# A change to a kernel

A Trainium2 kernel in Tile for eight cores. Each change is traced through the code before it is run; then its result is given, and at the end why.

## The inputs

From the reference program:

~~~python
kernel_name = 'mk_adaln_d1_jaxref_r8_79fd5a'
_drawn_inputs = setup_float32
def setup_float32(seed: int=0):
    np.random.seed(seed)
    _w = jnp.asarray
    def _L0_attn_setup():
        import jax, jax.numpy as jnp
        import numpy as np
        B, S, E = (2, 256, 128)
        H, W_SIZE = (16, 128)
        D = E // H
        key = jax.random.key(0)
        ks = jax.random.split(key, 7)
        std = 1.0 / np.sqrt(E)
        return {'x': jax.random.normal(ks[0], (B, S, E), dtype=jnp.float32), 'Wq': jax.random.normal(ks[1], (E, E), dtype=jnp.float32) * std, 'bq': jax.random.normal(ks[2], (E,), dtype=jnp.float32) * std, 'Wk': jax.random.normal(ks[3], (E, E), dtype=jnp.float32) * std, 'bk': jax.random.normal(ks[4], (E,), dtype=jnp.float32) * std, 'Wv': jax.random.normal(ks[5], (E, E), dtype=jnp.float32) * std, 'bv': jax.random.normal(ks[6], (E,), dtype=jnp.float32) * std}
    _L0_attn_in = _L0_attn_setup()
    def _L0_ffn_setup():
        import jax, jax.numpy as jnp
        import numpy as np
        D_MODEL = 128
        N_EXPERTS = 8
        TOP_K = 2
        FFN_HIDDEN = 4 * D_MODEL
        key = jax.random.key(0)
        ks = jax.random.split(key, 6)
        def xavier(k, shape):
            fan_in, fan_out = (shape[-2], shape[-1])
            lim = jnp.sqrt(6.0 / (fan_in + fan_out))
            return jax.random.uniform(k, shape, jnp.float32, -lim, lim)
        x = jax.random.normal(ks[0], (4, 256, D_MODEL), jnp.float32)
        w_gate = xavier(ks[1], (N_EXPERTS, D_MODEL))
        W1 = xavier(ks[2], (N_EXPERTS, D_MODEL, FFN_HIDDEN))
        b1 = jnp.zeros((N_EXPERTS, FFN_HIDDEN), jnp.float32)
        W2 = xavier(ks[3], (N_EXPERTS, FFN_HIDDEN, D_MODEL))
        b2 = jnp.zeros((N_EXPERTS, D_MODEL), jnp.float32)
        return {'x': x, 'w_gate': w_gate, 'W1': W1, 'b1': b1, 'W2': W2, 'b2': b2}
    _L0_ffn_in = _L0_ffn_setup()
    _L0_c = _w((lambda *s: np.random.randn(*s).astype(np.float32) * 0.05)(32, 128))
    _L0_wmod = _w((lambda *s: np.random.randn(*s).astype(np.float32) * 0.05)(128, 6 * 128) * 128 ** (-0.5))
    _d = {'L0_attn_x': _L0_attn_in['x'], 'L0_attn_Wq': _L0_attn_in['Wq'], 'L0_attn_bq': _L0_attn_in['bq'], 'L0_attn_Wk': _L0_attn_in['Wk'], 'L0_attn_bk': _L0_attn_in['bk'], 'L0_attn_Wv': _L0_attn_in['Wv'], 'L0_attn_bv': _L0_attn_in['bv'], 'L0_ffn_w_gate': _L0_ffn_in['w_gate'], 'L0_ffn_W1': _L0_ffn_in['W1'], 'L0_ffn_b1': _L0_ffn_in['b1'], 'L0_ffn_W2': _L0_ffn_in['W2'], 'L0_ffn_b2': _L0_ffn_in['b2'], 'L0_c': _L0_c, 'L0_wmod': _L0_wmod}
    _x0 = _d['L0_attn_x']
    _d['L0_attn_x'] = jax.random.normal(jax.random.fold_in(jax.random.key(0), 1), (32, 256, 128), dtype=_x0.dtype)
    del _x0
    return _d
def setup_float32(seed=0):
    import zlib
    import numpy as np
    out = dict(_drawn_inputs(seed))
    spreads = {'L0_ffn_b1': (0.0, 0.764), 'L0_ffn_b2': (0.0, 0.611)}
    factors = {'L0_attn_bq': 8.0, 'L0_attn_bk': 8.0, 'L0_attn_bv': 8.0}
    for name, (base, spread) in spreads.items():
        noise = np.random.default_rng([zlib.crc32(name.encode()), seed]).standard_normal(out[name].shape)
        drawn = base * np.exp(spread * noise) if base else spread * noise
        out[name] = jnp.asarray(drawn.astype(out[name].dtype))
    for name, factor in factors.items():
        out[name] = (out[name] * factor).astype(out[name].dtype)
    return out
def setup_inputs():
    return {k: jnp.asarray(v).astype(jnp.bfloat16) for k, v in setup_float32(0).items()}
~~~

## The kernel

This version passes the check below.

~~~python
import concourse.bass as bass
from concourse import mybir
from concourse.bass import MemoryType
F32 = mybir.dt.float32
BF16 = mybir.dt.bfloat16
I32 = mybir.dt.int32
ALU = mybir.AluOpType
ACTF = mybir.ActivationFunctionType
ENG = mybir.EngineType
AXX = mybir.AxisListType.X
NB = 4
S = 256
E = 128
H = 16
D = 8
NX = 8
HC = 4
SCALE = float(D) ** -0.5
LIMIT = 128
def input_shard_spec():
    shard = ("core_a", "core_b", "hbm")
    return {"L0_attn_x": (shard, None, None), "L0_c": (shard, None)}
def kernel(tc, ins, outs):
    nc = tc.nc
    x, out = ins["L0_attn_x"], outs[0]
    with (
        tc.sbuf_pool(name="const", bufs=1) as cp,
        tc.sbuf_pool(name="work", bufs=2) as wp,
        tc.sbuf_pool(name="probs", bufs=12) as pp,
        tc.sbuf_pool(name="gel", bufs=10) as gp,
        tc.tile_pool(name="dr", bufs=1, space=MemoryType.DRAM) as dp,
        tc.psum_pool(name="ps_s", bufs=3) as ps_s,
        tc.psum_pool(name="ps_o", bufs=1) as ps_o,
        tc.psum_pool(name="ps_t", bufs=1) as ps_t,
    ):
        xn = cp.tile([128, 2, NB, E], BF16, name="xn")
        xr = cp.tile([128, NB, 2, E], BF16, name="xr")
        c_sb = cp.tile([NB, E], BF16, name="c_sb")
        wq_sb = cp.tile([128, 3, E], BF16, name="wq_sb")
        wmod_sb = cp.tile([128, 6, E], BF16, name="wmod_sb")
        w1_sb = cp.tile([128, NX, 512], BF16, name="w1_sb")
        w2_sb = cp.tile([128, NX * HC, E], BF16, name="w2_sb")
        b1_sb = cp.tile([NX * HC, 128], BF16, name="b1_sb")
        b2_sb = cp.tile([NX, E], BF16, name="b2_sb")
        wg_sb = cp.tile([NX, E], BF16, name="wg_sb")
        bq16 = cp.tile([16, D], BF16, name="bq16")
        bk4 = cp.tile([4, 32], BF16, name="bk4")
        bv1 = cp.tile([1, E], BF16, name="bv1")
        xv = x.rearrange("b (i p) e -> i p b e", p=128)
        nc.sync.dma_start(out=xn[:, 0], in_=xv[0])
        nc.scalar.dma_start(out=c_sb[:], in_=ins["L0_c"][:, :])
        nc.scalar.dma_start(out=wmod_sb[:], in_=ins["L0_wmod"].rearrange("k (n e) -> k n e", n=6))
        for i, n, t in ((1, "k", bk4), (0, "q", bq16), (2, "v", bv1)):
            nc.sync.dma_start(out=t[:], in_=ins["L0_attn_b" + n].rearrange("(g d) -> g d", d=t.shape[1]))
            nc.sync.dma_start(out=wq_sb[:, i, :], in_=ins["L0_attn_W" + n][:, :])
        nc.sync.dma_start(out=xn[:, 1], in_=xv[1])
        nc.sync.dma_start(out=xr[:], in_=x.rearrange("b (p r) e -> p b r e", r=2))
        nc.sync.dma_start(out=wg_sb[:], in_=ins["L0_ffn_w_gate"][:, :])
        nc.sync.dma_start(out=b1_sb[:], in_=ins["L0_ffn_b1"].rearrange("e (h p) -> (e h) p", p=128))
        nc.sync.dma_start(out=b2_sb[:], in_=ins["L0_ffn_b2"][:, :])
        ident = cp.tile([128, 128], BF16, name="ident")
        nc.gpsimd.memset(ident[:], 0.0)
        nc.gpsimd.affine_select(out=ident[:], in_=ident[:], pattern=[[-1, 128]], compare_op=ALU.not_equal, fill=1.0, base=0, channel_multiplier=1)
        warm = cp.tile([128, 512], BF16, name="warm")
        nc.vector.memset(warm[:], 0.0)
        scr = cp.tile([128, 1], F32, name="scr")
        nc.scalar.activation(scr[:], warm[:, 0:1], ACTF.Exp)
        wqr = cp.tile([128, 16, 4, D], BF16, name="wqr")
        wkv = cp.tile([128, 2, E], BF16, name="wkv")
        e16 = cp.tile([16, 16, 64], BF16, name="e16")
        nc.vector.memset(e16[:], 0.0)
        nc.gpsimd.affine_select(out=e16[:], in_=e16[:], pattern=[[-1, 16], [0, 64]], compare_op=ALU.not_equal, fill=1.0, base=0, channel_multiplier=1)
        half8 = cp.tile([128, 8], F32, name="half8")
        nc.vector.memset(half8[:], -0.5)
        ones1 = cp.tile([128, 1], BF16, name="ones1")
        nc.vector.memset(ones1[:], 1.0)
        qT = cp.tile([128, S, H], BF16, name="qT")
        kT = cp.tile([128, S, H], BF16, name="kT")
        v_sb = [cp.tile([128, NB, 8, 2, 32], BF16, name="v_sb%d" % i) for i in range(2)]
        for t in v_sb:
            nc.vector.memset(t[:], 0.0)
            nc.vector.memset(t[:, :, :, :, 8:9], 1.0)
        ones_r = cp.tile([1, 128], BF16, name="ones_r")
        nc.vector.memset(ones_r[:], 1.0)
        mask4 = cp.tile([128, 4], F32, name="mask4")
        nc.vector.tensor_reduce(mask4[:], ident[:].rearrange("p (c g d) -> p g c d", c=4, d=D), mybir.AxisListType.XY, ALU.add)
        m01 = cp.tile([128, 2, S], F32, name="m01")
        ms = tc.manual_schedule(engines={ENG.PE, ENG.Activation, ENG.DVE, ENG.Pool})
        ms.__enter__()
        in_s = [True]
        def tps(dtype=F32, shape=(128, 512), name="t"):
            if in_s[0]:
                return ps_s.tile(list(shape), dtype, name=name, tag="s")
            return ps_t.tile(list(shape), dtype, name=name, tag="t")
        def dummy(n, ap):
            for _ in range(n):
                nc.tensor.matmul(ap, warm[:, 0:128], warm[:], start=True, stop=True)
        warm_ps = ps_o.tile([128, 512], F32, name="warm_ps", tag="o")
        dummy(5, warm_ps[:])
        pc = tps(BF16, (128, 8), name="p_c")
        nc.tensor.transpose(pc[:, 0:NB], c_sb[:], ident[0:NB, 0:NB])
        th_ = cp.tile([128, NB], F32, name="th_")
        nc.scalar.activation(th_[:], pc[:, 0:NB], ACTF.Tanh, scale=0.5)
        silu2 = cp.tile([128, NB], BF16, name="silu2")
        def stats2(srcs, tag):
            n = len(srcs)
            st = wp.tile([128, n, 6], F32, name="st", tag="st" + tag)
            mv = wp.tile([128, n, 2], F32, name="mv", tag="mv" + tag)
            rs = wp.tile([128, n], F32, name="rs", tag="rs" + tag)
            for i, s in enumerate(srcs):
                nc.vector.bn_stats(st[:, i, :], s)
            for i in range(n):
                nc.vector.bn_aggr(mv[:, i, :], st[:, i, :])
            nc.vector.tensor_scalar(rs[:], mv[:, :, 1], 1e-5, None, ALU.add)
            return mv, rs
        def rsqrt(rs):
            n = rs.shape[1]
            nc.gpsimd.tensor_tensor(rs[:], rs[:], half8[:, 0:n], ALU.pow)
        def weight_T(i):
            p = tps(BF16, (128, 128), name="p_w")
            nc.tensor.transpose(p[:], wq_sb[:, i, :], ident[:])
            return p
        dummy(3, warm_ps[:])
        pk = weight_T(1)
        nc.scalar.copy(wkv[:, 0], pk[:])
        pq = weight_T(0)
        nc.scalar.copy(wqr[:], pq[:].rearrange("p (g d) -> p g d", d=D)[:, :, None, :].to_broadcast([128, 16, 4, D]))
        ln0 = []
        for k in range(2):
            ln0.append(stats2([xn[:, 0, b, :] for b in (2 * k, 2 * k + 1)], "a%d" % k))
            rsqrt(ln0[k][1])
            if k == 0:
                nc.vector.scalar_tensor_tensor(silu2[:], th_[:], 1.0, pc[:, 0:NB], ALU.add, ALU.mult)
        pm = tps(F32, (128, 6, NB), name="pm")
        for n in range(6):
            nc.tensor.matmul(pm[:, n, :], wmod_sb[:, n, :], silu2[:], start=True, stop=True)
        dummy(2, warm_ps[:])
        mod = cp.tile([128, 6, NB], F32, name="mod")
        bsp = cp.tile([128, 16], F32, name="bsp")
        bkd = cp.tile([128, 4], F32, name="bkd")
        bqp = cp.tile([16, 16, D], BF16, name="bqp")
        bkp = cp.tile([4, 4, 32], BF16, name="bkp")
        def bias_pad():
            nc.vector.tensor_copy(bqp[:], bq16[:][:, None, :].to_broadcast([16, 16, D]))
            nc.vector.tensor_copy(bkp[:], bk4[:][:, None, :].to_broadcast([4, 4, 32]))
        def bias_setup():
            pbs = tps(F32, (128, 32), name="p_bs")
            nc.tensor.matmul(pbs[:, 0:4], bkp[:].rearrange("g c d -> g (c d)"), ident[0:4, 0:4], start=True, stop=True)
            nc.tensor.matmul(pbs[:, 16:32], bqp[:].rearrange("g c d -> g (c d)"), ident[0:16, 0:16], start=True, stop=True)
            nc.vector.tensor_copy(bkd[:], pbs[:, 0:4])
            nc.vector.tensor_copy(bsp[:], pbs[:, 16:32])
        def late_consts():
            nc.gpsimd.memset(m01[:], 1.0)
            nc.gpsimd.affine_select(out=m01[:], in_=m01[:], pattern=[[-1, 2], [1, S]], compare_op=ALU.is_ge, fill=0.0, base=128, channel_multiplier=-2)
            nc.gpsimd.affine_select(out=m01[:], in_=m01[:], pattern=[[1, 2], [-1, S]], compare_op=ALU.is_gt, fill=0.0, base=128, channel_multiplier=2)
        hT = cp.tile([128, NB, S], BF16, name="hT")
        def ln1_z(th, k, mv, rs):
            z = wp.tile([128, 2, E], BF16, name="z1", tag="z1%d" % k)
            for i in range(2):
                nc.vector.tensor_scalar(z[:, i, :], xn[:, th, 2 * k + i, :], mv[:, i, 0:1], rs[:, i : i + 1], ALU.subtract, ALU.mult)
            return z
        def ln1_T(z):
            p = tps(BF16, (128, 2, 128), name="p_z")
            for i in range(2):
                nc.tensor.transpose(p[:, i, :], z[:, i, :], ident[:])
            return p
        def ln1_evac(th, k, p, act):
            for i in range(2):
                b = 2 * k + i
                dst = hT[:, b, th * 128 : th * 128 + 128]
                if act:
                    nc.scalar.activation(dst, p[:, i, :], ACTF.Identity, scale=mod[:, 1, b : b + 1], bias=mod[:, 0, b : b + 1])
                else:
                    nc.vector.tensor_scalar(dst, p[:, i, :], mod[:, 1, b : b + 1], mod[:, 0, b : b + 1], ALU.mult, ALU.add)
        z0 = ln1_z(0, 0, *ln0[0])
        nc.vector.tensor_scalar(mod[:], pm[:], 0.5, None, ALU.mult)
        nc.vector.tensor_scalar(mod[:, 1::3, :], mod[:, 1::3, :], 1.0, None, ALU.add)
        bias_pad()
        z1 = ln1_z(0, 1, *ln0[1])
        in_s[0] = False
        warm_alt = ps_s.tile([128, 512], F32, name="warm_alt", tag="s")
        pq0 = [ps_t.tile([128, 8, 64], F32, name="p_q0", tag="t"), ps_o.tile([128, 8, 64], F32, name="p_q1", tag="o")]
        in_s[0] = True
        def rows(ch, q):
            if ch < 2:
                return hT[:, q, ch * 64 : ch * 64 + 64]
            return hT[:, 2 * (ch - 2) + q % 2, 128 + (q // 2) * 64 : 192 + (q // 2) * 64]
        def bias_mm(p, gh):
            for c in range(4):
                nc.tensor.matmul(p[32 * c : 32 * c + 32].rearrange("p g t -> p (g t)"), bqp[:, 0:4].rearrange("g c d -> g (c d)"), e16[:, gh * 8 : gh * 8 + 8, :].rearrange("p g t -> p (g t)"), start=True, stop=False)
        def q_mm(p, ch, gh, first):
            for gi in range(8):
                for q in range(4):
                    nc.tensor.matmul(p[32 * q : 32 * q + 32, gi, :], wqr[:, gh * 8 + gi].rearrange("p a d -> p (a d)"), rows(ch, q), start=first, stop=first or gi == 7)
        def q_out(p, ch, gh, act):
            dst = qT[:, ch * 64 : ch * 64 + 64, gh * 8 : gh * 8 + 8].rearrange("p t g -> p g t")
            if act:
                nc.scalar.copy(dst, p)
            else:
                nc.vector.tensor_tensor(dst, p, bsp[:, gh * 8 : gh * 8 + 8][:, :, None].to_broadcast([128, 8, 64]), ALU.add)
        def q_chunk(ch, gh):
            p = tps(F32, (128, 8, 64), name="p_q")
            q_mm(p, ch, gh, True)
            q_out(p[:], ch, gh, False)
        def k_chunk(ch):
            p = tps(F32, (128, 4, 64), name="p_k")
            for G in range(4):
                for q in range(4):
                    nc.tensor.matmul(p[32 * q : 32 * q + 32, G, :], wkv[:, 0, G * 32 : G * 32 + 32], rows(ch, q), start=True, stop=True)
            for G in range(4):
                nc.vector.scalar_tensor_tensor(
                    kT[:, ch * 64 : ch * 64 + 64, G * 4 : G * 4 + 4], p[:, G, :, None].to_broadcast([128, 64, 4]), bkd[:, G : G + 1],
                    mask4[:][:, None, :].to_broadcast([128, 64, 4]), ALU.add, ALU.mult)
        v_dr = [dp.tile([NB, 128, E], BF16, name="v_dr%d" % i) for i in range(2)]
        v_nat = [cp.tile([128, NB, E], BF16, name="v_nat%d" % i) for i in range(2)]
        def v_proj(th, act):
            p = tps(F32, (128, NB, E), name="p_v")
            nc.tensor.matmul(p[:], ones_r[:], bv1[:][:, None, :].to_broadcast([1, NB, E]), start=True, stop=False)
            for c in range(NB):
                nc.tensor.matmul(p[:, c, :], hT[:, c, th * 128 : th * 128 + 128], wkv[:, 1], start=False, stop=c == NB - 1)
            if act:
                nc.scalar.copy(v_nat[th][:], p[:])
            else:
                nc.vector.tensor_copy(v_nat[th][:], p[:])
            nc.sync.dma_start(out=v_dr[th][:].rearrange("c t e -> t c e"), in_=v_nat[th][:])
            nc.sync.dma_start(out=v_sb[th][:].rearrange("p c k j x -> p (c k j) x")[:, :, 0:D], in_=v_dr[th][:].rearrange("c (k t) (g d) -> (t g) (c k) d", t=8, d=D))
        at = cp.tile([128, NB, 2, E], F32, name="at")
        recs = cp.tile([128, 8, 16], F32, name="recs")
        x1 = cp.tile([128, NB, 2, E], F32, name="x1")
        h2T = cp.tile([128, NB, S], BF16, name="h2T")
        cw = cp.tile([128, NB, 2, NX], F32, name="cw")
        gates = cp.tile([128, 2, NB, E], F32, name="gates")
        qv = qT[:].rearrange("p t g -> p (t g)")
        kv = kT[:].rearrange("p t g -> p (t g)")
        one_reg = nc.gpsimd.to_reg(1.0)
        NS = 16
        st_ps, st_P, st_post = {}, {}, []
        def emit_qk(s):
            for u in (2 * s, 2 * s + 1):
                st_ps[u] = ps_s.tile([128, 2, 2, S], F32, name="s_ps", tag="s")
            for jb in range(2):
                for q in range(4):
                    nc.tensor.matmul(
                        st_ps[2 * s + q // 2][:, q % 2, jb, :],
                        kv[32 * q : 32 * q + 32, s * 256 + jb * 128 : s * 256 + jb * 128 + 128],
                        qv[32 * q : 32 * q + 32, s * 256 : s * 256 + 256],
                        start=True, stop=True,
                    )
        def emit_exp(u):
            P = pp.tile([128, 2, 2, S], BF16, name="P")
            st_P[u] = P
            nc.scalar.activation(P[:], st_ps.pop(u)[:], ACTF.Exp, scale=SCALE)
            nc.gpsimd.affine_select(out=P[:, :, 0, 128:256], in_=P[:, :, 0, 128:256], pattern=[[0, 2], [-1, 128]], compare_op=ALU.is_ge, fill=one_reg, base=0, channel_multiplier=1)
            nc.gpsimd.affine_select(out=P[:, :, 1, 0:128], in_=P[:, :, 1, 0:128], pattern=[[0, 2], [1, 128]], compare_op=ALU.is_gt, fill=one_reg, base=0, channel_multiplier=-1)
        def v_of(s, q, jb):
            if s < 8:
                return v_sb[0][:, q, s, jb, :]
            pr, k = (s - 8) // 4, s % 4
            return v_sb[1][:, 2 * pr + q % 2, 4 * (q // 2) + k, jb, :]
        oo_of, oT_of = {}, {}
        def emit_pv(s):
            if s % 2 == 0:
                oo_of[s // 2] = ps_o.tile([128, 512], F32, name="o_ps", tag="o")
            o = oo_of[s // 2]
            for jb in range(2):
                for q in range(4):
                    nc.tensor.matmul(o[32 * q : 32 * q + 32, 0:256], v_of(s, q, jb), st_P[2 * s + q // 2][:, q % 2, jb, :], start=(jb == 0), stop=(jb == 1))
            for u in (2 * s, 2 * s + 1):
                st_P.pop(u)
            oT = wp.tile([128, 256], BF16, name="oT")
            nc.vector.tensor_copy(oT[:], o[:, 0:256])
            oT_of[s] = oT
        sel9 = ident[:].rearrange("p (q x) -> p q x", q=4)[:, :, 0:9]
        def emit_t(s):
            oT, g = oT_of.pop(s), s // 2
            o = oo_of[g][:, 256:400].rearrange("p (t q r d) -> p t q r d", t=2, q=4, r=2)
            for r in range(2):
                nc.tensor.matmul(o[:, s % 2, :, r, :], oT[:, r::2], sel9, start=True, stop=True)
            if s % 2 == 0:
                return
            rec = recs[:, g].rearrange("p (t q r) -> p t q r", t=2, q=4)
            nc.vector.reciprocal(rec, o[:, :, :, :, 8])
            for t in range(2):
                h0 = s - 1 + t
                if s < 8:
                    dst = at[:, :, :, h0 * D : h0 * D + D].rearrange("p c r d -> p (c r) d")
                    src, rc, sh = o[:, t].rearrange("p q r d -> p (q r) d"), rec[:, t].rearrange("p q r -> p (q r)"), [128, 8, D]
                    nc.vector.tensor_tensor(dst, src[:, :, 0:8], rc[:, :, None].to_broadcast(sh), ALU.mult)
                else:
                    pr, k = (h0 - 8) // 4, h0 % 4
                    dst = at[:, 2 * pr : 2 * pr + 2, :, 64:128].rearrange("p c r (hh k d) -> p hh (c r) k d", hh=2, d=D)[:, :, :, k, :]
                    src, rc = o[:, t].rearrange("p (hh c) r d -> p hh (c r) d", hh=2), rec[:, t].rearrange("p (hh c) r -> p hh (c r)", hh=2)
                    nc.vector.tensor_tensor(dst, src[:, :, :, 0:8], rc[:, :, :, None].to_broadcast([128, 2, 4, D]), ALU.mult)
            if s % 4 == 3:
                if s < 8:
                    residual(slice(0, 4), slice((s // 4) * 32, (s // 4) * 32 + 32))
                else:
                    pr = (s - 8) // 4
                    residual(slice(2 * pr, 2 * pr + 2), slice(64, 128))
        def residual(bs, cols):
            n, nb = cols.stop - cols.start, bs.stop - bs.start
            nc.vector.tensor_tensor(x1[:, bs, :, cols], at[:, bs, :, cols], gates[:, 0, bs, cols][:, :, None, :].to_broadcast([128, nb, 2, n]), ALU.mult)
            nc.vector.tensor_tensor(x1[:, bs, :, cols], x1[:, bs, :, cols], xr[:, bs, :, cols], ALU.add)
        def guard(dst):
            rv = recs[:].rearrange("p g x -> p (g x)")
            g1 = wp.tile([128, 128], F32, name="g1_")
            nc.vector.tensor_scalar(g1[:], rv, 1e-30, None, ALU.is_ge)
            g2 = wp.tile([128, 128], F32, name="g2_")
            nc.vector.scalar_tensor_tensor(g2[:], rv, 1e20, g1[:], ALU.is_le, ALU.mult)
            nc.vector.tensor_reduce(dst, g2[:], AXX, ALU.min)
        def safe_attention():
            for s0, n in ((0, 8), (8, 4), (12, 4)):
                with tc.For_i(0, n, 1) as k:
                    qs = wp.tile([128, S], BF16, name="qs")
                    nc.vector.tensor_copy(qs[:], qv[:, bass.ds(k * 256 + s0 * 256, 256)])
                    ks = wp.tile([128, S], BF16, name="ks")
                    nc.vector.tensor_copy(ks[:], kv[:, bass.ds(k * 256 + s0 * 256, 256)])
                    for q in range(4):
                        if s0 == 0:
                            c, vv, h8 = q, v_sb[0][:, q : q + 1, bass.ds(k, 1)], k * 8
                        else:
                            c, hh = (s0 - 8) // 2 + q % 2, q // 2
                            vv, h8 = v_sb[1][:, c : c + 1, bass.ds(k + 4 * hh, 1)], k * 8 + (64 + 32 * hh)
                        vs = wp.tile([128, 1, 1, 2, 32], BF16, name="vs")
                        nc.vector.tensor_copy(vs[:], vv)
                        s = tps(F32, (128, 2, S), name="f_s")
                        for r in range(2):
                            nc.tensor.matmul(s[:, r, :], qs[32 * q : 32 * q + 32, r::2], ks[32 * q : 32 * q + 32, :], start=True, stop=True)
                        sm = wp.tile([128, 2, S], F32, name="f_sm")
                        nc.vector.tensor_tensor(sm[:], s[:], m01[:], ALU.mult)
                        nm = wp.tile([128, 2], F32, name="f_nm")
                        nc.vector.reduce_max(nm[:], sm[:], axis=AXX)
                        nc.vector.tensor_scalar(nm[:], nm[:], -SCALE, None, ALU.mult)
                        Pf = wp.tile([128, 2, S], BF16, name="f_P")
                        for r in range(2):
                            nc.scalar.activation(Pf[:, r, :], sm[:, r, :], ACTF.Exp, bias=nm[:, r : r + 1], scale=SCALE)
                        pt = tps(BF16, (128, 2, 2, 128), name="f_pt")
                        for r in range(2):
                            for jb in range(2):
                                nc.tensor.transpose(pt[:, r, jb, :], Pf[:, r, jb * 128 : jb * 128 + 128], ident[:])
                        PT = wp.tile([128, 2, 2, 128], BF16, name="f_PT")
                        nc.vector.tensor_copy(PT[:], pt[:])
                        po = tps(F32, (128, 2, 16), name="f_o")
                        for r in range(2):
                            for jb in range(2):
                                nc.tensor.matmul(po[:, r, 0:9], PT[:, r, jb, :], vs[:, 0, 0, jb, 0:9], start=(jb == 0), stop=(jb == 1))
                        fr = wp.tile([128, 2, 1], F32, name="f_r")
                        nc.vector.reciprocal(fr[:], po[:, :, 8:9])
                        nc.vector.tensor_tensor(at[:, c, :, bass.ds(h8, 8)], po[:, :, 0:8], fr[:].to_broadcast([128, 2, D]), ALU.mult)
        def post(pr):
            cs = (2 * pr, 2 * pr + 1)
            tiles = [(c, r) for c in cs for r in range(2)]
            mv, rs = stats2([x1[:, c, r, :] for c, r in tiles], "b")
            yield
            rsqrt(rs)
            yield
            z = wp.tile([128, 4, E], BF16, name="z2", tag="z2")
            for i, (c, r) in enumerate(tiles):
                nc.vector.tensor_scalar(z[:, i, :], x1[:, c, r, :], mv[:, i, 0:1], rs[:, i : i + 1], ALU.subtract, ALU.mult)
            yield
            p = tps(BF16, (128, 4, 128), name="p_z2")
            for i in range(4):
                nc.tensor.transpose(p[:, i, :], z[:, i, :], ident[:])
            for i, c in enumerate(cs):
                nc.vector.tensor_scalar(h2T[:, c, :], p[:, 2 * i : 2 * i + 2].rearrange("p a b -> p (a b)"), mod[:, 4, c : c + 1], mod[:, 3, c : c + 1], ALU.mult, ALU.add)
            yield
            pl = tps(F32, (128, 4, NX), name="p_l")
            for i, (c, r) in enumerate(tiles):
                nc.tensor.matmul(pl[:, i, :], h2T[:, c, r * 128 : (r + 1) * 128], wgT[:], start=True, stop=True)
            lg = wp.tile([128, 4, NX], F32, name="lg")
            nc.vector.tensor_copy(lg[:], pl[:])
            m8 = wp.tile([128, 4, 8], F32, name="m8")
            for i in range(4):
                nc.vector.max(m8[:, i, :], lg[:, i, :])
            sh4 = [128, 4, NX]
            df = wp.tile(sh4, F32, name="df")
            nc.vector.tensor_tensor(df[:], lg[:], m8[:, :, 0:1].to_broadcast(sh4), ALU.subtract)
            sel = wp.tile(sh4, F32, name="sel")
            nc.vector.tensor_tensor(sel[:], lg[:], m8[:, :, 1:2].to_broadcast(sh4), ALU.is_ge)
            yield
            tt = wp.tile(sh4, F32, name="tt")
            nc.scalar.activation(tt[:], df[:], ACTF.Tanh, scale=0.5)
            yield
            den = wp.tile(sh4, F32, name="den")
            nc.vector.tensor_scalar(den[:], tt[:], -1.0, 1.0, ALU.mult, ALU.add)
            nc.vector.reciprocal(den[:], den[:])
            ex = wp.tile(sh4, F32, name="ex")
            nc.vector.scalar_tensor_tensor(ex[:], tt[:], 1.0, den[:], ALU.add, ALU.mult)
            sm = wp.tile([128, 4, 1], F32, name="sm")
            nc.vector.reduce_sum(sm[:], ex[:], axis=AXX)
            nc.vector.reciprocal(sm[:], sm[:])
            nc.vector.tensor_tensor(ex[:], ex[:], sel[:], ALU.mult)
            nc.vector.tensor_tensor(cw[:, cs[0] : cs[1] + 1].rearrange("p a r e -> p (a r) e"), ex[:], sm[:].to_broadcast(sh4), ALU.mult)
            yield
        smal = cp.tile([128, 64], F32, name="smal")
        wgT = cp.tile([128, NX], BF16, name="wgT")
        b1T = smal[:, 0:32]
        def small_T():
            p = tps(BF16, (128, 64), name="p_sm")
            nc.tensor.transpose(p[:, 0:32], b1_sb[:], ident[0:32, 0:32])
            nc.tensor.transpose(p[:, 32:40], wg_sb[:], ident[0:NX, 0:NX])
            nc.vector.tensor_copy(smal[:, 0:40], p[:, 0:40])
            nc.vector.tensor_copy(wgT[:], smal[:, 32:40])
        def gate_rows():
            g2 = mod[:, 2::3, :]
            sg = cp.tile([128, 2, NB], F32, name="g_sg")
            nc.vector.tensor_scalar(sg[:], g2, 0.0, 0.5, ALU.is_ge, ALU.subtract)
            ab = cp.tile([128, 2, NB], F32, name="g_ab")
            nc.vector.tensor_tensor(ab[:], g2, sg[:], ALU.mult)
            gc = cp.tile([128, 2, NB], F32, name="g_c")
            nc.vector.tensor_scalar(ab[:], ab[:], 4.0, 0.5, ALU.mult, ALU.max)
            nc.vector.tensor_tensor(gc[:], ab[:], sg[:], ALU.mult)
            hi = cp.tile([128, 2, NB], BF16, name="g_hi")
            nc.vector.tensor_copy(hi[:], gc[:])
            lo = cp.tile([128, 2, NB], BF16, name="g_lo")
            nc.vector.tensor_tensor(lo[:], gc[:], hi[:], ALU.subtract)
            yield
            for i in range(2):
                for hb in range(2):
                    p = tps(F32, (128, 2, 128), name="p_gt")
                    for b in range(2):
                        for k, part in enumerate((hi, lo)):
                            nc.tensor.matmul(p[:, b, :], part[:, i, 2 * hb + b : 2 * hb + b + 1].to_broadcast([128, 128]), ident[:], start=(k == 0), stop=(k == 1))
                    nc.vector.tensor_copy(gates[:, i, 2 * hb : 2 * hb + 2], p[:])
                    yield
        def ln_th1():
            stats = [stats2([xn[:, 1, b, :] for b in (2 * k, 2 * k + 1)], "a%d" % k) for k in range(2)]
            yield
            for _, rs in stats:
                rsqrt(rs)
            yield
            zs = [ln1_z(1, k, *stats[k]) for k in range(2)]
            yield
            ln1_evac(1, 0, ln1_T(zs[0]), False)
            yield
            ln1_evac(1, 1, ln1_T(zs[1]), False)
            yield
        l1, gr = ln_th1(), gate_rows()
        def nx(g):
            return lambda: next(g)
        def big_weights():
            nc.sync.dma_start(out=w1_sb[:], in_=ins["L0_ffn_W1"].rearrange("e d h -> d e h"))
            nc.sync.dma_start(out=w2_sb[:], in_=ins["L0_ffn_W2"].rearrange("e (h p) d -> p (e h) d", p=128))
        bg = {
            0: [lambda: k_chunk(1), nx(l1)],
            1: [nx(l1), lambda: q_chunk(1, 0), nx(l1)],
            2: [lambda: q_chunk(1, 1)],
            3: [nx(l1), nx(l1), lambda: v_proj(1, False), big_weights],
            4: [lambda: k_chunk(2), nx(gr)],
            5: [lambda: q_chunk(2, 0)],
            6: [lambda: q_chunk(2, 1), nx(gr), nx(gr)],
            7: [small_T],
            8: [lambda: k_chunk(3)],
            9: [lambda: q_chunk(3, 0)],
            10: [lambda: q_chunk(3, 1)],
            11: [nx(gr), nx(gr)],
        }
        pv_at = {3: [0], 4: [1], 5: [2], 6: [3], 7: [4, 5], 8: [6], 9: [7], 10: [8], 11: [9], 12: [10, 11], 13: [12], 14: [13], 15: [14]}
        NC0 = 4 * E + 2
        obs = [cp.tile([128, NC0 if hf == 0 else 4 * E], BF16, name="ob%d" % hf) for hf in range(2)]
        everys = [cp.tile([128, 8, NC0 if hf == 0 else 4 * E], BF16, name="every%d" % hf) for hf in range(2)]
        nc.gpsimd.memset(obs[0][:, 4 * E : NC0], 1.0)
        accs, pys, gs_of, phs = {}, {}, {}, {}
        def ffn_bias(half):
            cwb = wp.tile([128, 4, NX], BF16, name="cwb")
            nc.vector.tensor_copy(cwb[:], cw[:, 2 * half : 2 * half + 2].rearrange("p a r e -> p (a r) e"))
            pcw = tps(BF16, (128, 512), name="p_cw")
            for t in range(4):
                nc.tensor.transpose(pcw[0:NX, t * 128 : (t + 1) * 128], cwb[:, t, :], ident[:])
            cwT = wp.tile([NX, 512], BF16, name="cwT")
            nc.vector.tensor_copy(cwT[:], pcw[0:NX, :])
            yield
            pb = tps(F32, (128, 4, E), name="p_b")
            for t in range(4):
                nc.tensor.matmul(pb[:, t, :], cwT[:, t * 128 : (t + 1) * 128], b2_sb[:], start=True, stop=True)
            nc.vector.tensor_tensor(accs[half][:], accs[half][:], pb[:], ALU.add)
            yield
        def g1(half, e, hp):
            rhs = h2T[:, 2 * half : 2 * half + 2, :].rearrange("p a b -> p (a b)")
            ph = ps_s.tile([128, 2, 512], F32, name="p_h", tag="s")
            phs[(half, e, hp)] = ph
            for k in range(2):
                hc = hp * 2 + k
                nc.tensor.matmul(ph[:, k, :], w1_sb[:, e, hc * 128 : (hc + 1) * 128], rhs, start=True, stop=True)
        def gelu(half, e, hp):
            ph = phs.pop((half, e, hp))
            for k in range(2):
                hc = hp * 2 + k
                g = gp.tile([128, 512], BF16, name="g")
                nc.scalar.activation(g[:], ph[:, k, :], ACTF.Gelu, bias=b1T[:, e * HC + hc : e * HC + hc + 1])
                gs_of.setdefault((half, e), []).append(g)
        def g2(half, e, part):
            pool, tag = ((ps_o, "o"), (ps_t, "t"))[part]
            py, gs = pool.tile([128, 2, E], F32, name="p_y", tag=tag), gs_of[(half, e)]
            if e == 0 and part == 0:
                accs[half] = wp.tile([128, 4, E], F32, name="acc")
            acc = accs[half]
            for t in (2 * part, 2 * part + 1):
                for hc in range(HC):
                    nc.tensor.matmul(py[:, t % 2, :], gs[hc][:, t * 128 : (t + 1) * 128], w2_sb[:, e * HC + hc, :], start=(hc == 0), stop=(hc == HC - 1))
            for t in (2 * part, 2 * part + 1):
                wcol = cw[:, 2 * half + t // 2, t % 2, e : e + 1]
                if e == 0:
                    nc.vector.tensor_scalar(acc[:, t, :], py[:, t % 2, :], wcol, None, ALU.mult)
                else:
                    nc.vector.scalar_tensor_tensor(acc[:, t, :], py[:, t % 2, :], wcol, acc[:, t, :], ALU.mult, ALU.add)
        def finish_half(half):
            acc = accs[half]
            for bi in range(2):
                av = acc[:, 2 * bi : 2 * bi + 2, :]
                nc.vector.tensor_tensor(av, av, gates[:, 1, half * 2 + bi, :][:, None, :].to_broadcast([128, 2, E]), ALU.mult)
                nc.vector.tensor_tensor(obs[half][:, bi * 256 : bi * 256 + 256].rearrange("p (r e) -> p r e", r=2), av, x1[:, half * 2 + bi], ALU.add)
        ov = out.rearrange("(k h b) (p r) e -> h p k b r e", k=8, h=2, r=2)
        def gather(half):
            ev, iv = everys[half][:], obs[half][:]
            with tc.collective(replica_groups=[list(range(8))], shared_outs=[ev], sems=1) as cc:
                (recv,) = cc.sems
                cc.remote_dma_broadcast_einops(ev, iv, remote_sem=recv, repeat="R p f -> S p R f")
                cc.wait_inc(recv, 16, acquire=[ev])
            for b in range(2):
                nc.sync.dma_start(out=ov[half][:, :, b].rearrange("p k r e -> p k (r e)"), in_=everys[half][:, :, b * 256 : b * 256 + 256])
        for gh in range(2):
            bias_mm(pq0[gh], gh)
        pz = ln1_T(z0)
        dummy(1, warm_alt[:])
        ln1_evac(0, 0, pz, True)
        pz = ln1_T(z1)
        dummy(2, warm_alt[:])
        ln1_evac(0, 1, pz, False)
        bias_setup()
        pvw = weight_T(2)
        nc.scalar.copy(wkv[:, 1], pvw[:])
        k_chunk(0)
        for gh in range(2):
            q_mm(pq0[gh], 0, gh, False)
            q_out(pq0[gh][:], 0, gh, True)
        v_proj(0, True)
        late_consts()
        in_s[0] = False
        emit_qk(0)
        tq = []
        for s in range(NS):
            emit_exp(2 * s)
            emit_exp(2 * s + 1)
            if s + 1 < NS:
                emit_qk(s + 1)
            for v in pv_at.get(s, ()):
                if tq:
                    emit_t(tq.pop())
                emit_pv(v)
                tq.append(v)
            for f in bg.get(s, ()):
                f()
            if s >= 14:
                if not st_post:
                    st_post.append(post(0))
                for _ in range(2):
                    next(st_post[0], None)
        for v in (15,):
            emit_t(tq.pop())
            emit_pv(v)
            tq.append(v)
        emit_t(tq.pop())
        in_s[0] = True
        guard(obs[0][:, 4 * E : 4 * E + 1])
        b0, b1, post1 = ffn_bias(0), ffn_bias(1), post(1)
        halfsteps = [(half, e, hp) for half in range(2) for e in range(NX) for hp in range(2)]
        g1(*halfsteps[0])
        pend = []
        for k, (half, e, hp) in enumerate(halfsteps):
            gelu(half, e, hp)
            if k + 1 < len(halfsteps):
                g1(*halfsteps[k + 1])
            if k < 3:
                next(st_post[0], None)
            if k >= 2:
                ph, pe, _ = halfsteps[k - 2]
                g2(ph, pe, hp)
                if pe == NX - 1 and hp == 1:
                    finish_half(ph)
                    gather(ph)
            if 3 <= k:
                next(b0, None)
            if 3 <= k:
                next(post1, None)
            if 20 <= k:
                next(b1, None)
            if k == 30:
                ok8 = wp.tile([128, 1], BF16, name="ok8")
                nc.vector.tensor_reduce(ok8[:], everys[0][:, :, 4 * E], AXX, ALU.min)
                pg = tps(F32, (128, 8), name="p_g")
                nc.tensor.matmul(pg[0:1, 0:1], ok8[:], ones1[:], start=True, stop=True)
                fl = wp.tile([1, 1], I32, name="fl")
                nc.vector.tensor_copy(fl[:], pg[0:1, 0:1])
        g2(1, NX - 1, 0)
        g2(1, NX - 1, 1)
        finish_half(1)
        ms.__exit__(None, None, None)
        gather(1)
        good = nc.values_load(fl[:], min_val=0, max_val=128)
        with tc.If(good < LIMIT):
            safe_attention()
            for pr in range(2):
                residual(slice(2 * pr, 2 * pr + 2), slice(0, E))
                for _ in post(pr):
                    pass
            for half in range(2):
                for e in range(NX):
                    gs_of.pop((half, e), None)
                    for hp in range(2):
                        g1(half, e, hp)
                        gelu(half, e, hp)
                    for part in range(2):
                        g2(half, e, part)
                for _ in ffn_bias(half):
                    pass
                finish_half(half)
                gather(half)
~~~

## The check

Each version is built for the chip and then run in the instruction-level simulator with its race detector on. The run must end, and the outputs must be finite and agree with the reference within bounds. A version can fail by a data race, a semaphore race, a deadlock, NaN or inf, wrong values, a read of memory that it has not written, or a refusal by the build. The simulator fills memory that was never written with NaN and refuses most reads of bytes that still belong to an earlier tile. Tile gives a tile its slot at its first write; tiles of one tag take their slots in the order in which the code first writes them, while other ready work may be reordered; a deadlock over slots is found when the kernel is built. The race detector takes semaphore waits and drains, with what follows from them, as order. Queue order serves between TensorE's matmuls and transposes, except in the row-tile case below; on another engine it does not order a compute instruction's write after an earlier compute instruction's read, whatever the distance. It also counts as data races, when nothing orders them, two engines on one PSUM bank and 32-partition quadrant, reads included; two matmuls from different row tiles of one tiling mode into one bank and quadrant; and two Pool instructions in which different Q7 cores both read or both write the same 16 partitions, the cores being counted from each operand's start partition. A wait on an engine's compute instruction covers its earlier compute instructions. Most reads of SBUF or PSUM bytes last written under another tensor's name are refused, padding included.

## Change 1, to the kernel above

~~~diff
--- before.py
+++ after.py
@@ -26,7 +26,7 @@
     with (
         tc.sbuf_pool(name="const", bufs=1) as cp,
         tc.sbuf_pool(name="work", bufs=2) as wp,
-        tc.sbuf_pool(name="probs", bufs=12) as pp,
+        tc.sbuf_pool(name="probs", bufs=16) as pp,
         tc.sbuf_pool(name="gel", bufs=10) as gp,
         tc.tile_pool(name="dr", bufs=1, space=MemoryType.DRAM) as dp,
         tc.psum_pool(name="ps_s", bufs=3) as ps_s,
@@ -76,16 +76,16 @@
         nc.vector.memset(ones1[:], 1.0)
         qT = cp.tile([128, S, H], BF16, name="qT")
         kT = cp.tile([128, S, H], BF16, name="kT")
-        v_sb = [cp.tile([128, NB, 8, 2, 32], BF16, name="v_sb%d" % i) for i in range(2)]
+        v_sb = [cp.tile([128, 32, 32], BF16, name="v_sb%d" % i) for i in range(4)]
         for t in v_sb:
             nc.vector.memset(t[:], 0.0)
-            nc.vector.memset(t[:, :, :, :, 8:9], 1.0)
+            nc.vector.memset(t[:, :, 8:9], 1.0)
         ones_r = cp.tile([1, 128], BF16, name="ones_r")
         nc.vector.memset(ones_r[:], 1.0)
         mask4 = cp.tile([128, 4], F32, name="mask4")
         nc.vector.tensor_reduce(mask4[:], ident[:].rearrange("p (c g d) -> p g c d", c=4, d=D), mybir.AxisListType.XY, ALU.add)
         m01 = cp.tile([128, 2, S], F32, name="m01")
-        ms = tc.manual_schedule(engines={ENG.PE, ENG.Activation, ENG.DVE, ENG.Pool})
+        ms = tc.manual_schedule(engines={ENG.PE, ENG.Activation, ENG.DVE, ENG.Pool, ENG.SP})
         ms.__enter__()
         in_s = [True]
         def tps(dtype=F32, shape=(128, 512), name="t"):
@@ -202,7 +202,7 @@
             p = tps(F32, (128, 8, 64), name="p_q")
             q_mm(p, ch, gh, True)
             q_out(p[:], ch, gh, False)
-        def k_chunk(ch):
+        def k_chunk(ch, between=None):
             p = tps(F32, (128, 4, 64), name="p_k")
             for G in range(4):
                 for q in range(4):
@@ -211,7 +211,9 @@
                 nc.vector.scalar_tensor_tensor(
                     kT[:, ch * 64 : ch * 64 + 64, G * 4 : G * 4 + 4], p[:, G, :, None].to_broadcast([128, 64, 4]), bkd[:, G : G + 1],
                     mask4[:][:, None, :].to_broadcast([128, 64, 4]), ALU.add, ALU.mult)
-        v_dr = [dp.tile([NB, 128, E], BF16, name="v_dr%d" % i) for i in range(2)]
+                if between is not None:
+                    next(between, None)
+        v_dr = [dp.tile([64 * NB, E], BF16, name="v_dr%d" % i) for i in range(4)]
         v_nat = [cp.tile([128, NB, E], BF16, name="v_nat%d" % i) for i in range(2)]
         def v_proj(th, act):
             p = tps(F32, (128, NB, E), name="p_v")
@@ -222,8 +224,12 @@
                 nc.scalar.copy(v_nat[th][:], p[:])
             else:
                 nc.vector.tensor_copy(v_nat[th][:], p[:])
-            nc.sync.dma_start(out=v_dr[th][:].rearrange("c t e -> t c e"), in_=v_nat[th][:])
-            nc.sync.dma_start(out=v_sb[th][:].rearrange("p c k j x -> p (c k j) x")[:, :, 0:D], in_=v_dr[th][:].rearrange("c (k t) (g d) -> (t g) (c k) d", t=8, d=D))
+            for i in range(2):
+                ch = 2 * th + i
+                src = v_nat[th][64 * i : 64 * i + 64] if th == 0 else v_nat[th][:, 2 * i : 2 * i + 2]
+                nc.sync.dma_start(out=v_dr[ch][:].rearrange("(c t) e -> t c e", c=src.shape[1]), in_=src)
+            for ch in (2 * th, 2 * th + 1):
+                nc.sync.dma_start(out=v_sb[ch][:, :, 0:D], in_=v_dr[ch][:].rearrange("(k t) (g d) -> (t g) k d", t=8, d=D))
         at = cp.tile([128, NB, 2, E], F32, name="at")
         recs = cp.tile([128, 8, 16], F32, name="recs")
         x1 = cp.tile([128, NB, 2, E], F32, name="x1")
@@ -253,10 +259,7 @@
             nc.gpsimd.affine_select(out=P[:, :, 0, 128:256], in_=P[:, :, 0, 128:256], pattern=[[0, 2], [-1, 128]], compare_op=ALU.is_ge, fill=one_reg, base=0, channel_multiplier=1)
             nc.gpsimd.affine_select(out=P[:, :, 1, 0:128], in_=P[:, :, 1, 0:128], pattern=[[0, 2], [1, 128]], compare_op=ALU.is_gt, fill=one_reg, base=0, channel_multiplier=-1)
         def v_of(s, q, jb):
-            if s < 8:
-                return v_sb[0][:, q, s, jb, :]
-            pr, k = (s - 8) // 4, s % 4
-            return v_sb[1][:, 2 * pr + q % 2, 4 * (q // 2) + k, jb, :]
+            return v_sb[s // 4][:, (q * 4 if s < 8 else (q % 2) * 8 + (q // 2) * 4) * 2 + (s % 4) * 2 + jb, :]
         oo_of, oT_of = {}, {}
         def emit_pv(s):
             if s % 2 == 0:
@@ -267,7 +270,7 @@
                     nc.tensor.matmul(o[32 * q : 32 * q + 32, 0:256], v_of(s, q, jb), st_P[2 * s + q // 2][:, q % 2, jb, :], start=(jb == 0), stop=(jb == 1))
             for u in (2 * s, 2 * s + 1):
                 st_P.pop(u)
-            oT = wp.tile([128, 256], BF16, name="oT")
+            oT = wp.tile([128, 256], BF16, name="oT", bufs=3)
             nc.vector.tensor_copy(oT[:], o[:, 0:256])
             oT_of[s] = oT
         sel9 = ident[:].rearrange("p (q x) -> p q x", q=4)[:, :, 0:9]
@@ -276,6 +279,8 @@
             o = oo_of[g][:, 256:400].rearrange("p (t q r d) -> p t q r d", t=2, q=4, r=2)
             for r in range(2):
                 nc.tensor.matmul(o[:, s % 2, :, r, :], oT[:, r::2], sel9, start=True, stop=True)
+            for _ in range(4):
+                nc.tensor.matmul(oo_of[g][:, 400:512], warm[:, 0:128], warm[:, 0:112], start=True, stop=True)
             if s % 2 == 0:
                 return
             rec = recs[:, g].rearrange("p (t q r) -> p t q r", t=2, q=4)
@@ -309,20 +314,20 @@
             nc.vector.scalar_tensor_tensor(g2[:], rv, 1e20, g1[:], ALU.is_le, ALU.mult)
             nc.vector.tensor_reduce(dst, g2[:], AXX, ALU.min)
         def safe_attention():
-            for s0, n in ((0, 8), (8, 4), (12, 4)):
-                with tc.For_i(0, n, 1) as k:
+            for s0 in (0, 4, 8, 12):
+                with tc.For_i(0, 4, 1) as k:
                     qs = wp.tile([128, S], BF16, name="qs")
                     nc.vector.tensor_copy(qs[:], qv[:, bass.ds(k * 256 + s0 * 256, 256)])
                     ks = wp.tile([128, S], BF16, name="ks")
                     nc.vector.tensor_copy(ks[:], kv[:, bass.ds(k * 256 + s0 * 256, 256)])
                     for q in range(4):
-                        if s0 == 0:
-                            c, vv, h8 = q, v_sb[0][:, q : q + 1, bass.ds(k, 1)], k * 8
+                        if s0 < 8:
+                            c, base, h8 = q, q * 8, k * 8 + s0 * 8
                         else:
                             c, hh = (s0 - 8) // 2 + q % 2, q // 2
-                            vv, h8 = v_sb[1][:, c : c + 1, bass.ds(k + 4 * hh, 1)], k * 8 + (64 + 32 * hh)
-                        vs = wp.tile([128, 1, 1, 2, 32], BF16, name="vs")
-                        nc.vector.tensor_copy(vs[:], vv)
+                            base, h8 = (q % 2) * 16 + hh * 8, k * 8 + (64 + 32 * hh)
+                        vs = wp.tile([128, 2, 32], BF16, name="vs")
+                        nc.vector.tensor_copy(vs[:], v_sb[s0 // 4][:, bass.ds(k * 2 + base, 2), :])
                         s = tps(F32, (128, 2, S), name="f_s")
                         for r in range(2):
                             nc.tensor.matmul(s[:, r, :], qs[32 * q : 32 * q + 32, r::2], ks[32 * q : 32 * q + 32, :], start=True, stop=True)
@@ -343,7 +348,7 @@
                         po = tps(F32, (128, 2, 16), name="f_o")
                         for r in range(2):
                             for jb in range(2):
-                                nc.tensor.matmul(po[:, r, 0:9], PT[:, r, jb, :], vs[:, 0, 0, jb, 0:9], start=(jb == 0), stop=(jb == 1))
+                                nc.tensor.matmul(po[:, r, 0:9], PT[:, r, jb, :], vs[:, jb, 0:9], start=(jb == 0), stop=(jb == 1))
                         fr = wp.tile([128, 2, 1], F32, name="f_r")
                         nc.vector.reciprocal(fr[:], po[:, :, 8:9])
                         nc.vector.tensor_tensor(at[:, c, :, bass.ds(h8, 8)], po[:, :, 0:8], fr[:].to_broadcast([128, 2, D]), ALU.mult)
@@ -405,13 +410,18 @@
             g2 = mod[:, 2::3, :]
             sg = cp.tile([128, 2, NB], F32, name="g_sg")
             nc.vector.tensor_scalar(sg[:], g2, 0.0, 0.5, ALU.is_ge, ALU.subtract)
+            yield
             ab = cp.tile([128, 2, NB], F32, name="g_ab")
             nc.vector.tensor_tensor(ab[:], g2, sg[:], ALU.mult)
+            yield
             gc = cp.tile([128, 2, NB], F32, name="g_c")
             nc.vector.tensor_scalar(ab[:], ab[:], 4.0, 0.5, ALU.mult, ALU.max)
+            yield
             nc.vector.tensor_tensor(gc[:], ab[:], sg[:], ALU.mult)
+            yield
             hi = cp.tile([128, 2, NB], BF16, name="g_hi")
             nc.vector.tensor_copy(hi[:], gc[:])
+            yield
             lo = cp.tile([128, 2, NB], BF16, name="g_lo")
             nc.vector.tensor_tensor(lo[:], gc[:], hi[:], ALU.subtract)
             yield
@@ -443,19 +453,19 @@
             nc.sync.dma_start(out=w2_sb[:], in_=ins["L0_ffn_W2"].rearrange("e (h p) d -> p (e h) d", p=128))
         bg = {
             0: [lambda: k_chunk(1), nx(l1)],
-            1: [nx(l1), lambda: q_chunk(1, 0), nx(l1)],
-            2: [lambda: q_chunk(1, 1)],
-            3: [nx(l1), nx(l1), lambda: v_proj(1, False), big_weights],
-            4: [lambda: k_chunk(2), nx(gr)],
-            5: [lambda: q_chunk(2, 0)],
-            6: [lambda: q_chunk(2, 1), nx(gr), nx(gr)],
+            1: [nx(l1), lambda: q_chunk(1, 0)],
+            2: [nx(l1), lambda: q_chunk(1, 1), nx(l1)],
+            3: [nx(l1)],
+            4: [lambda: v_proj(1, False), lambda: k_chunk(2, gr), big_weights],
+            5: [lambda: q_chunk(2, 0), nx(gr), nx(gr), nx(gr)],
+            6: [lambda: q_chunk(2, 1), nx(gr)],
             7: [small_T],
             8: [lambda: k_chunk(3)],
             9: [lambda: q_chunk(3, 0)],
             10: [lambda: q_chunk(3, 1)],
             11: [nx(gr), nx(gr)],
         }
-        pv_at = {3: [0], 4: [1], 5: [2], 6: [3], 7: [4, 5], 8: [6], 9: [7], 10: [8], 11: [9], 12: [10, 11], 13: [12], 14: [13], 15: [14]}
+        pv_at = {4: [0], 5: [1], 6: [2], 7: [3], 8: [4, 5], 9: [6], 10: [7], 11: [8, 9], 12: [10, 11], 13: [12], 14: [13], 15: [14]}
         NC0 = 4 * E + 2
         obs = [cp.tile([128, NC0 if hf == 0 else 4 * E], BF16, name="ob%d" % hf) for hf in range(2)]
         everys = [cp.tile([128, 8, NC0 if hf == 0 else 4 * E], BF16, name="every%d" % hf) for hf in range(2)]
@@ -535,18 +545,23 @@
             q_mm(pq0[gh], 0, gh, False)
             q_out(pq0[gh][:], 0, gh, True)
         v_proj(0, True)
-        late_consts()
         in_s[0] = False
         emit_qk(0)
         tq = []
         for s in range(NS):
             emit_exp(2 * s)
             emit_exp(2 * s + 1)
+            pvs = pv_at.get(s, ())
+            for v in pvs[:1]:
+                if tq:
+                    emit_t(tq.pop())
+                emit_pv(v)
+                tq.append(v)
             if s + 1 < NS:
                 emit_qk(s + 1)
-            for v in pv_at.get(s, ()):
-                if tq:
-                    emit_t(tq.pop())
+            if tq:
+                emit_t(tq.pop())
+            for v in pvs[1:]:
                 emit_pv(v)
                 tq.append(v)
             for f in bg.get(s, ()):
@@ -556,11 +571,10 @@
                     st_post.append(post(0))
                 for _ in range(2):
                     next(st_post[0], None)
-        for v in (15,):
+        if tq:
             emit_t(tq.pop())
-            emit_pv(v)
-            tq.append(v)
-        emit_t(tq.pop())
+        emit_pv(15)
+        emit_t(15)
         in_s[0] = True
         guard(obs[0][:, 4 * E : 4 * E + 1])
         b0, b1, post1 = ffn_bias(0), ffn_bias(1), post(1)
@@ -585,6 +599,8 @@
                 next(post1, None)
             if 20 <= k:
                 next(b1, None)
+            if k == 4:
+                late_consts()
             if k == 30:
                 ok8 = wp.tile([128, 1], BF16, name="ok8")
                 nc.vector.tensor_reduce(ok8[:], everys[0][:, :, 4 * E], AXX, ALU.min)
~~~

### Trace

1. The hunks in order.
 - `probs` goes from 12 to 16 slots.
 - `v_sb` becomes four `[128, 32, 32]` tiles, with matching memsets.
 - `ENG.SP` joins the manual schedule.
 - `k_chunk` takes a generator `between`.
 - `v_dr` becomes four `[256, E]` DRAM tiles, and `v_proj` issues four DMAs.
 - `v_of` is re-indexed.
 - `oT` gets `bufs=3`.
 - `emit_t` gains four filler matmuls into columns 400:512 of the `o` bank.
 - `safe_attention` loops over four groups with new `vs` slices.
 - `gate_rows` gains five yields.
 - `bg` and `pv_at` are re-timed.
 - The main loop puts one PV before `emit_qk`, and the tail changes.
 - `late_consts` moves to `k == 4`.

2. Space. A `P` tile is 2·2·256·2 = 2048 B per partition, so `probs` grows by 8 KiB. The four `v_sb` tiles are 2048 B each, 8192 B in all as before, and one more `oT` is 512 B. The big tiles (`w1_sb`, `w2_sb`, `qT`, `kT` at 8 KiB each, `everys` near 16 KiB, `probs` 32 KiB, `gel` 10 KiB, the 2 to 4 KiB tiles) come to roughly 150 KiB, well under about 208. PSUM is unchanged: 3·2 + 1 + 1 = 8 banks.

3. Do the new V layouts address the same tokens? For th=0, `src = v_nat[0][64*i : 64*i+64]` is [64, 4, 128], so c=4 and row = c·64 + t. The load `"(k t) (g d) -> (t g) k d"` with t=8 gives k = c·8 + t//8, 32 values, filling [128, 32, 8]. `v_of` for s=5, q=2, jb=1 gives tile 1, index 16 + 2 + 1 = 19: batch 2, chunk tokens 24..31, global 88..95. Head 5 covers tokens 80..95, and jb=1 is the upper eight. This agrees.

4. For th=1, `src = v_nat[1][:, 2*i : 2*i+2]` is [128, 2, 128], so row = c·128 + t and k = c·16 + t//8. For s=14, q=3, jb=0 the index is (8+4)·2 + 4 = 28 in tile 3: c=1, k16=12. The old form was batch 3, 4·1+2 = 6, jb 0, and 2·6 = 12. These are equal. The maximum index is 16+8+6+1 = 31, within 32.

5. Who writes every byte of `v_sb[ch]`? The memset covers the tile, column 8 becomes 1.0, and the DMA fills `0:D`. `v_dr[ch]` receives 64·4 or 128·2 rows, all 256 in both cases. The Trainium skill's DMA page says queue placement does not order a DMA that reads what another wrote. Here both go through one tile `v_dr[ch]`, a tracked write-then-read, so a completion wait stands between them. Largest descriptor count: 128·32 = 4096 runs over 16 engines.

6. Could in-order SP block itself? Its sequence inside the block is v_proj(0): two stores, two loads; v_proj(1): the same; `big_weights`; then gather(0)'s output DMAs. The stores wait on ACT or DVE copies emitted earlier, the loads on the stores, the weights on no data of the kernel, and gather(0) on a collective after FFN half 0. Half 0 needs the weights, which come earlier on SP. No wait points forward. How the builder places a collective's own instructions under this option is not printed.

7. P slots. Step s writes tiles 2s and 2s+1 before any PV. At step 4 ten are live, then pv 0 frees two. At step 5 it is 12−2 = 10, at step 8 it is 18−8 = 10, at step 9 it is 20−12 = 8, at step 11 it is 24−16 = 8, and at step 15 it is 32−28 = 4. The maximum of 10 fits in 16.

8. PV and T order. Steps 4 to 7: pv v, then qk, then t v. Step 8: pv4, qk9, t4, pv5, leaving tq=[5]. Step 9: t5, pv6, qk10, t6. Step 11: pv8, qk12, t8, pv9. Step 12: t9, pv10, qk13, t10, pv11. Step 13: t11, pv12, t12. Step 15: pv14, t14. The tail finds `tq` empty and does pv15, t15. Every s occurs once.

9. `ps_o` has one slot. Each even pv first-writes a new `o`, so the preceding odd t must come earlier: pv2 after t1, pv4 after t3, pv6 after t5, pv8 after t7 (step 10), pv10 after t9, pv12 after t11, pv14 after t13. All hold, so no slot cycle forms. `oT` never has more than one live.

10. Do the fillers damage the bank? `start=True` clears written bits over the bank's quadrants, as the Trainium skill's PSUM page states, leaving data. The fillers follow both `sel9` matmuls, each a complete group. The PV groups for s closed with `stop=(jb == 1)`, and pv s+1 begins with its own start. No group is open. Columns 400+112 = 512 fit, and K is 128, so no second row tile is involved.

11. Can DVE read that bank during a filler? For odd s, `nc.vector.reciprocal(rec, o[...])` is emitted after the fillers, in columns disjoint from theirs. Tracking is by bank for two engines within a tensor, so the reciprocal waits for the last filler. For even s there is no DVE read before pv s+1; the earlier `oT` copy precedes the `sel9` matmuls through `oT`. The next `o` waits for release of this one, fillers included.

12. `k_chunk(2, gr)` calls `next(gr)` four times, the first three while it still holds the single `ps_t` slot for later reads. A `p_gt` allocated in one of those three would need a second slot and deadlock. The four calls reach `sg`, the first `ab`, the clamp, and the `gc` product, with no PSUM. Step 5's three reach `hi`, `lo`, and gate block 0; step 6 gives block 1; step 11 blocks 2 and 3. That is 4+3+1+2 = 10, all yields. `gates[:, 0]` is complete at step 6, before t3's `residual` at step 7.

13. `ln_th1`: stats at step 0, rsqrt at 1, z at 2, evac 0 late in step 2, evac 1 at 3. `v_proj(1)` and `k_chunk(2)` at step 4 read the finished `hT`. qk(4) at step 3 has k at 0 and q at 1 and 2; qk(8) at step 7 has k at 4, q at 5 and 6; pv8 at step 11 has `v_proj(1)` from 4.

14. `post(0)` starts at step 14. Batches 0 and 1 need the residuals of t3 (step 7), t7 (step 10) and t11 (step 13). `h2T` comes at its fourth `next`, in step 15, before `g1` of half 0. `guard` reads `recs` after t15 has filled g=7.

15. `m01` is written at `k == 4` and read only in `safe_attention`, later. The Pool instructions are the same in-place operations on one start partition.

16. Fallback: s0=4 gives h8 = k·8+32, reaching columns 32..63. `bass.ds(k*2+base, 2)` has a maximum start of 6+24 = 30. `vs[:, jb, 0:9]` matches the two-row copy.

17. Nothing fails in the printed lines. The riskiest new access is the filler write beside DVE's reads of the same bank, closed by the emission order before `nc.vector.reciprocal(rec, ...)` with bank tracking. Residual doubt lies in `bufs=3` on a single tile and in SP under the manual schedule with a collective, whose builder code is not shown. The forecast is a pass.

Verdict before the run: it passes the check (chance of passing: 80 in 100).

### Result

The version passed the check.

## Why change 1 passed

A near version read memory that it had not written, or went out of bounds:

~~~text
concourse.bass_interp.WorkerFailure: Worker process crashed during simulation: 1 (exit code 1), 2 (exit code 1), 3 (exit code 1), 4 (exit code 1), 5 (exit code 1), 6 (exit code 1), 7 (exit code 1), 8 (exit code 1)
Worker 1 raised RuntimeError: Attempt to read data for sbuf tensor gates_263 (id: 59) accessed memory that's partially uninitialized
(The other workers' errors are in this exception's `raised`, and on stderr.)
~~~

From that version to this one:

~~~diff
--- before.py
+++ after.py
@@ -458,7 +458,7 @@
             3: [nx(l1)],
             4: [lambda: v_proj(1, False), lambda: k_chunk(2, gr), big_weights],
-            5: [lambda: q_chunk(2, 0), nx(gr), nx(gr)],
+            5: [lambda: q_chunk(2, 0), nx(gr), nx(gr), nx(gr)],
             6: [lambda: q_chunk(2, 1), nx(gr)],
-            7: [nx(gr), small_T],
+            7: [small_T],
             8: [lambda: k_chunk(3)],
             9: [lambda: q_chunk(3, 0)],
~~~

The place that could most easily break is the hand-counted advance of `gate_rows`. The change adds five yields, so ten `next` calls finish it, and the eighth writes `gates[:, 0, 2:4]`. The first reader is `emit_t(3)`: its `residual(slice(0, 4), ...)` reads `gates[:, 0, bs, cols]` for all four batches. With `pv_at` 7: [3], that call is emitted in step 7, ahead of `for f in bg.get(s, ())`.

The passing version makes four calls in `k_chunk(2, gr)`, three at step 5 and one at step 6: eight, so both halves of `gates[:, 0]` are written in time. The near version made 4 + 2 + 1 = 7 by then and left the eighth, `nx(gr)`, in step 7's list, after the read. Only batches 0 and 1 were written, which fits "partially uninitialized" on `gates_263`. The message does not name the reader, but the printed code leaves one: only the first multiply in `residual` reads `gates[:, 0]`, and `gates[:, 1]`, which `finish_half` reads after the attention loop, is complete at step 11 in both versions.

The rule comes from the code and the check: a read emitted before its writer has nothing to wait for, and the simulator refuses most reads of unwritten bytes. In the kernel before the change, `gate_rows` needed only three calls to fill both halves, one at step 4 and two at step 6, again before t3.

The trace in hindsight. The forecast was right. Step 12 decided it: it counted 4+3+1+2 = 10 calls, placed gate block 1 at step 6 and put t3's `residual` at step 7, which is the boundary that the near version crosses. Step 17 named the filler matmuls as the riskiest access, while the near run failed on `gates`, a place that step 12 had already closed. Step 17's doubts about `bufs=3` and SP in the manual schedule are settled for this build and simulator run; step 6 had left the collective's placement to unprinted builder code. The chip was not run.

To carry over. When yields are added to a generator that a schedule advances by hand, recount the calls made before the first reader of each block it writes, and check whether that reader is emitted before or after the same step's background list.
